# A change to a kernel

A Trainium2 kernel in Tile. Each change is traced through the code before it is run; then its result is given, and at the end why.

## The inputs

The reference program's inputs, by name, type and shape:

~~~text
x: float32 [32, 128, 128]
cond_1024: float32 [32, 128]
L0_cond_Wx: float32 [128, 512]
L0_cond_Wh: float32 [128, 512]
L0_cond_b: float32 [512]
L0_ffn_norm_weight: float32 [128]
L0_ffn_router_w: float32 [8, 128]
L0_ffn_sw1: float32 [128, 512]
L0_ffn_sb1: float32 [512]
L0_ffn_sw2: float32 [512, 128]
L0_ffn_sb2: float32 [128]
L0_ffn_ew1: float32 [8, 128, 512]
L0_ffn_eb1: float32 [8, 512]
L0_ffn_ew2: float32 [8, 512, 128]
L0_ffn_eb2: float32 [8, 128]
~~~

## The kernel

This version passes the check below. Parts that the changes do not touch are left out, as marked.

~~~python
from contextlib import ExitStack
from bisect import bisect_right
import numpy as np
import concourse.bacc as bacc
import concourse.bass as bass
import concourse.tile as _tile
from concourse import mybir
from concourse._compat import with_exitstack
from concourse.bass_utils import run_bass_kernel_spmd
from concourse.masks import make_identity, make_upper_triangular
F32 = mybir.dt.float32
F16 = mybir.dt.float16
I32 = mybir.dt.int32
AF = mybir.ActivationFunctionType
ALU = mybir.AluOpType
AX = mybir.AxisListType
N, T, D, H, E = 32, 128, 128, 512, 8
TPT = 4
NT = T // TPT
WS = 64.0
IWS = 1.0 / WS
FS = 16.0
IYS = 1.0 / (FS * FS)
W1, W2, B2, B1, WF = 1024, 0, 2048, 2176, 2184
RL = 2184
HOP = {
    ("DVE", "DVE"): 128, ("DVE", "ACT"): 130, ("ACT", "DVE"): 148, ("ACT", "ACT"): 130,
    ("DVE", "PE"): 150, ("ACT", "PE"): 160, ("PE", "ACT"): 198, ("PE", "DVE"): 198,
    ("DVE", "POOL"): 155, ("POOL", "DVE"): 80, ("ACT", "POOL"): 160, ("POOL", "ACT"): 80,
    ("POOL", "POOL"): 100, ("PE", "PE"): 0,
}
VERBOSE = False
WGAP, WFRAC = 250, 0.5
NL1, NYO, NZ = 2, 1, 3
TAIL, TL1 = (0, 1, 2), 2
PLAN = (("s", 8), ("s", 9), ("s", 8), ("s", 6), ("d", 1))
# ... lines 37 to 43 stand in the diff
NW = 5
NXB = 4
FINE = 1
class Op:
    __slots__ = ("eng", "start", "end", "fn", "lat", "seq")
class Sched:
    def __init__(self):
        self.busy = {}
        self.ops = []
    def _slot(self, eng, t, cost):
        iv = self.busy.setdefault(eng, [])
        k = max(bisect_right(iv, (t, 0)) - 1, 0)
        while k < len(iv):
            s, e = iv[k]
            if t + cost <= s:
                return t
            t = max(t, e)
            k += 1
        return t
    def hold(self, res, t0, t1):
        iv = self.busy.setdefault(res, [])
        iv.insert(bisect_right(iv, (t0, t1)), (t0, t1))
    @staticmethod
    def ready(eng, deps, war=(), after=0):
        r = after
        for d in deps:
            r = max(r, d.end + d.lat + HOP.get((d.eng, eng), 60))
        for d in war:
            r = max(r, d.end + d.lat + (0 if d.eng == eng else HOP.get((d.eng, eng), 60)))
        return r
    def op(self, eng, cost, fn, deps=(), war=(), lat=0, after=0, also=()):
        return self.any([(eng, cost, fn)], deps, war, lat, after, also)
    def any(self, alts, deps=(), war=(), lat=0, after=0, also=()):
        best = None
        for eng, cost, fn in alts:
            t = self.ready(eng, deps, war, after)
            while True:
                t1 = self._slot(eng, t, cost)
                for r in also:
                    t1 = self._slot(r, t1, cost)
# ... lines 84 to 86 left out
            if best is None or t + cost < best[0]:
                best = (t + cost, t, eng, cost, fn)
        _, t, eng, cost, fn = best
        o = Op()
        o.eng, o.start, o.end, o.fn, o.lat, o.seq = eng, t, t + cost, fn, lat, len(self.ops)
        self.hold(eng, t, t + cost)
        for r in also:
            self.hold(r, t, t + cost)
        self.ops.append(o)
        return o
    def dma(self, fn, nbytes, deps=(), war=(), sp=475, hw=450, n=1, rate=360, after=0):
        o = self.op("SP", sp * n, fn, deps, war, after=after)
        x = int(nbytes / rate)
        t = self._slot("DE", o.end - sp + hw + 650, x)
        self.hold("DE", t, t + x)
        o.lat = t + x + 900 - o.end
        return o
    def emit(self):
        for o in sorted(self.ops, key=lambda o: (o.start, o.seq)):
            o.fn()
@with_exitstack
def kernel_body(ctx, tc, x, cond, wx, wh, lb, nw, rw, sw1, sb1, sw2, sb2, ew1, eb1, ew2, eb2, out):
    nc = tc.nc
    S = Sched()
    for e in ("PE", "ACT", "DVE", "POOL", "SP"):
        S.hold(e, 0, 560)
    cp = ctx.enter_context(tc.tile_pool(name="cp", bufs=1))
    pp = ctx.enter_context(tc.tile_pool(name="pp", bufs=1, space=bass.MemoryType.PSUM))
    def sb(shape, dt, name):
        return cp.tile(shape, dt, name=name)
    def ring(n, shape, dt, name):
        return [cp.tile(shape, dt, name=f"{name}{i}") for i in range(n)]
    ident = sb([128, 128], F32, "ident")
    ident16 = sb([128, 128], F16, "ident16")
    ones16 = sb([128, 128], F16, "ones16")
# ... lines 122 to 125 left out
    lraw = ring(2, [128, 512], F32, "lraw")
    lbraw = sb([4, 128], F32, "lbraw")
    lsel = sb([36, 4], F32, "lsel")
    selx = sb([36, TPT, 3, N], F16, "selx")
    sely = sb([36, 128], F16, "sely")
# ... lines 131 to 136 left out
    RC = RL + (1024 if FULL else 0)
    recf = sb([128, E + 1, RC // 2], F32, "rec")
    rec = recf.bitcast(F16)
# ... lines 140 to 145 left out
    live = {}
    def tl(name, i, shape, dt, bufs=4):
# ... lines 148 to 159 left out
    def hl(t): return hl2(t // TPT)[:, t % TPT, :]
# ... lines 161 to 163 left out
    XB = [b.rearrange("p a b -> p (a b)")[:, 0:TPT * 3 * N].rearrange("p (s g n) -> p s g n", s=TPT, g=3) for b in XBF]
    YB = YBF.rearrange("p a (b n) -> p (a b) n", n=N)
# ... lines 166 to 206 left out
    def split(dsth, dstl, src, dep, war=(), n=512, scale=WS):
        c2 = int(69 + 0.52 * n)
        o1 = S.any([
            ("DVE", c2, lambda: nc.vector.tensor_scalar(dsth, src, scale, None, ALU.mult)),
            ("ACT", int(93 + 0.83 * n), lambda: nc.scalar.activation(dsth, src, AF.Copy, scale=scale)),
        ], [dep])
        o2 = S.op("DVE", int(69 + 1.03 * n),
                  lambda: nc.vector.scalar_tensor_tensor(dstl, src, scale, dsth, ALU.mult, ALU.subtract), [dep, o1])
        return [o1, o2]
# ... lines 216 to 220 left out
            hi.append(S.op(*(("DVE", 202, lambda s_=s_: nc.vector.tensor_scalar(dst[:, 0, s_], src[:, s_], WS, None, ALU.mult)) if alts == "D" else
                             ("ACT", 307, lambda s_=s_: nc.scalar.activation(dst[:, 0, s_], src[:, s_], AF.Copy, scale=WS))), [o]))
        for h, (d, s_) in zip(hi, ((0, slice(0, 256)), (1, slice(256, 512)))):
            lo.append(S.op("DVE", 335, lambda s_=s_: nc.vector.scalar_tensor_tensor(dst[:, 1, s_], src[:, s_], WS, dst[:, 0, s_], ALU.mult, ALU.subtract), [h]))
# ... lines 225 to 230 left out
    o_x0t = S.op("PE", 110 * CD, lambda: nc.tensor.transpose(P0, xall[:, 0, :], ident), [o_x[0], o_id])
    o_x0h = S.op("ACT", 160, lambda: nc.scalar.activation(xTl(0)[:, 0, 0, :], P0, AF.Copy), [o_x0t])
    o_x0l = S.op("DVE", 202, lambda: nc.vector.tensor_tensor(xTl(0)[:, 0, 1, :], P0, xTl(0)[:, 0, 0, :], ALU.subtract), [o_x0h])
    H0 = YO[0][:, 0:N]
    o_h0t = S.op("PE", 60 * CD, lambda: nc.tensor.transpose(H0, craw, ident[0:N, 0:N]), [o_c, o_id])
# ... lines 236 to 238 left out
        o_h0h = S.op("DVE", 102, lambda: nc.vector.tensor_copy(hh(-1), H0), [o_h0t])
        o_h0l = S.op("DVE", 102, lambda: nc.vector.tensor_tensor(hl(-1), H0, hh(-1), ALU.subtract), [o_h0h])
        o_lbh = S.op("DVE", 135, lambda: nc.vector.tensor_scalar(lb16[0:4, :], lbraw, WS, None, ALU.mult), [o_lb, o_init])
        o_lbs = S.op("DVE", 202, lambda: nc.vector.scalar_tensor_tensor(lb16[32:36, :], lbraw, WS, lb16[0:4, :], ALU.mult, ALU.subtract), [o_lbh])
# ... lines 243 to 246 left out
    zuse = {}
# ... lines 248 to 254 left out
    def xgroup(g):
        use = sum((o_xuse.get(j, []) for j in range(4 * g - 8, 4 * g - 4)), [])
        r_, x_ = xr(g), xTl(g)
        parts = [(1, 2), (2, 4)] if g == 0 else [(0, 2), (2, 4)]
        los = []
# ... lines 260 to 264 left out
            hi = S.any([("DVE", 68 + 67 * n, lambda a=a, b=b, src=src: nc.vector.tensor_copy(r_[:, a:b, 0, :], src)),
                        ("ACT", 95 + 106 * n, lambda a=a, b=b, src=src: nc.scalar.activation(r_[:, a:b, 0, :], src, AF.Copy))],
                       [o_x[4 * g + a]], o_xd.get(g - 2, []))
            lo = S.op("DVE", 69 + 133 * n, lambda a=a, b=b, src=src: nc.vector.tensor_tensor(r_[:, a:b, 1, :], src, r_[:, a:b, 0, :], ALU.subtract),
                      [hi], o_xd.get(g - 2, []))
# ... lines 270 to 281 left out
    def prefetch(j):
        xt = xTl(j // 4)[:, j % 4]
        X, Y = XB[j % 2], YB[:, (j % 4) * 4:(j % 4) * 4 + 4, :]
        pdeps = o_xt[j] + [o_lbs, o_sel] + o_wxs
        wy = [o_tanhg[j - 1]] if j % 4 == 0 and j else [o_pre[j - 1][-1]] if j else []
        def part(g, s0, s1):
# ... lines 288 to 294 left out
        by = lambda: nc.tensor.matmul(Y, lhsT=lb16, rhs=sely, start=j % 4 == 0, stop=False, skip_group_check=True)
# ... lines 296 to 300 left out
        else:
            mms.append(S.op("PE", 164, bx, pdeps, war))
            for g in range(3):
                mms.append(S.op("PE", 168, part(g, 0, 4), pdeps, war + mms))
            mms.append(S.op("PE", 224, lambda: (by(), part(3, 0, 4)()), pdeps, wy, also=("Y",)))
        o_xuse[j] = mms
        o_pre[j] = mms
    def prefetch_rest():
        xt = xTl(0)[:, 0]
        for g in range(4):
            def fn(g=g):
                for a, b in X3:
                    nc.tensor.matmul(YB[:, 1:4, :] if g == 3 else XB[0][:, 1:4, g, :], lhsT=wxl[:, a, g * 128:g * 128 + 128],
                                     rhs=xt[:, b, N:128], start=False, stop=False, skip_group_check=True)
            o_pre[0].append(S.op("PE", 250, fn, o_pre[0], o_sig[0] + [o_tanhg[0]], also=("Y",) if g == 3 else ()))
    made = {}
    def mk(name, t, inst, *old):
        inst = inst.ins
        made.setdefault((name, t), []).append(inst)
        for n, k in old:
            for i in made.get((n, k), ()):
                tc.declare_no_dep(inst, i, reason="ordered through the recurrence")
    def mm(o, l, r, stop):
        return nc.tensor.matmul(o, lhsT=l, rhs=r, start=False, stop=stop, skip_group_check=True)
# ... lines 325 to 329 left out
    def lstm_step(j, s):
# ... lines 331 to 337 left out
        def lo_fn(gs):
            def fn():
                for g in gs:
                    cs = slice(g * 128, g * 128 + 128)
                    mk('p1', t, mm(dst(j, s, g), whl[:, 0, cs], hl(t - 1), True))
            return fn
        p0 = S.op("PE", 205, hi_fn, [hh_d] + o_whs, o_pre[j])
        p1 = S.op("PE", 27, lo_fn((3,)), [hl_d, p0])
        p2 = S.op("PE", 81, lo_fn((0, 1, 2)), [hl_d, p1])
        a0 = S.op("ACT", 78, lambda: mk('a0', t, nc.scalar.activation(gt(t)[:, 2, :], dst(j, s, 3), AF.Tanh, scale=IWS), ('a0', t - 4)), [p1], war_gt.get(t - 2, []))
        a1 = S.op("ACT", 105, lambda: mk('a1', t, nc.scalar.activation(gt(t)[:, 0:2, :], XB[j % 2][:, s, 0:2, :], AF.Sigmoid, scale=IWS), ('a1', t - 4)), [p2], war_gt.get(t - 2, []))
        a2 = S.op("ACT", 78, lambda: mk('a2', t, nc.scalar.activation(gt(t)[:, 4, :], XB[j % 2][:, s, 2, :], AF.Sigmoid, scale=IWS), ('a2', t - 4)), [p2], war_gt.get(t - 2, []))
        d0 = S.op("DVE", 135, lambda: nc.vector.tensor_tensor(prod(t), gt(t)[:, 0:2, :], gt(t)[:, 2:4, :], ALU.mult), [a0, a1, c_prev])
        d1 = S.op("DVE", 102, lambda: nc.vector.tensor_tensor(gt(t + 1)[:, 3, :], prod(t)[:, 0, :], prod(t)[:, 1, :], ALU.add), [d0])
        a3 = S.op("ACT", 120, lambda: mk('a3', t, nc.scalar.activation(tnh(t), gt(t + 1)[:, 3, :], AF.Tanh), ('a3', t - 4)), [d1])
        d2 = S.op("DVE", 102, lambda: mk('d2', t, nc.vector.tensor_tensor(hh(t), gt(t)[:, 4, :], tnh(t), ALU.mult), *[('p0', t - 15 + i) for i in range(2)]), [a3, a2], [])
        d3 = S.op("DVE", 102, lambda: nc.vector.tensor_tensor(h32(t), gt(t)[:, 4, :], tnh(t), ALU.mult), [a3, a2])
        d4 = S.op("DVE", 102, lambda: mk('d4', t, nc.vector.tensor_tensor(hl(t), h32(t), hh(t), ALU.subtract), *[('p1', t - 15 + i) for i in range(2)]), [d2, d3], [])
        war_gt[t] = [d0, d3, a3]
        o_tanhg[j] = a0
        S.hold("Y", p1.start - 30, a0.end + 170)
        o_sig.setdefault(j, []).extend([a1, a2])
        c_prev, hh_d, hl_d = d1, d2, d4
        o_hs.setdefault(j, []).append(d4)
    o_xt[0] = [o_x0h, o_x0l]
    prefetch(0)
    for j in range(NT):
# ... lines 365 to 371 left out
        elif j % 8 == 4:
# ... lines 373 to 376 left out
            prefetch(j + 1)
    lstm_end = o_hs[NT - 1][-1].end
    for i, b in enumerate(TAIL):
        bank = XBF[b] if b < 2 else YBF
        (L1F if i < TL1 else YOF).append(bank if i < TL1 else bank[:, 0, :])
        (p_use if i < TL1 else y_use)[(len(L1F) if i < TL1 else len(YOF)) - 1] = {"zr": o_sig[NT - 1] + o_sig[NT - 2] + [o_tanhg[NT - 1]]}
    first = o_wxs + o_whs
    rwu = {-2: first, -1: first}
    def rec_w(e, which, k):
        src = (sw1 if e == E else ew1[e]) if which == 0 else (sw2 if e == E else ew2[e])
        stg = wraw[k % 4]
        if which == 0:
            o = ld(stg, src, 262144, (), rwu.get(k - 4, []))
            b = W1
# ... lines 391 to 397 stand in the diff
                                      ("ACT", 518, lambda: nc.scalar.activation(f, stg, AF.Copy, scale=FS))], [o])]
        return rwu[k]
    o_nw = dma(lambda: nc.sync.dma_start(nwb, nw[None, :].to_broadcast([128, D])), 65536)
    o_rr = ld(rraw, rw, 4096)
    o_b1 = dma(lambda: (nc.sync.dma_start(b1raw[0:E, :], eb1), nc.sync.dma_start(b1raw[E:E + 1, :], sb1[None, :])), 20000, n=2)
    def b2_fn():
        nc.sync.dma_start(b2raw[0:E, :], eb2)
        nc.sync.dma_start(b2raw[E:E + 1, :], sb2[None, :])
    o_b2 = dma(b2_fn, 9000, n=2)
    o_i16 = S.op("ACT", 200, lambda: nc.scalar.activation(ident16, ident, AF.Copy), [o_id])
    o_rwT = S.op("PE", 60, lambda: nc.tensor.transpose(M1[:, 0:E], rraw, ident[0:E, 0:E]), [o_rr, o_id])
    o_rwc = S.op("DVE", 80, lambda: nc.vector.tensor_copy(rwf, M1[:, 0:E]), [o_rwT])
    o_rws = split(rwt[:, 0, :], rwt[:, 1, :], rwf, o_rwc, n=8)
    o_zb2 = S.op("POOL", 1000, lambda: nc.gpsimd.memset(rec[:, :, B2:B1], 0.0))
# ... lines 412 to 414 left out
    o_b1t = S.op("PE", 240, b1t_fn, [o_b1, o_id])
    o_b1c = S.op("DVE", 120, lambda: nc.vector.tensor_scalar(
        rec[:, :, B1:WF].bitcast(F32), M1[:, 128:192].rearrange("p (c e) -> p e c", c=4)[:, 0:E + 1, :], FS, None, ALU.mult), [o_b1t])
    o_b2h = split(b2hl[:, 0, :], b2hl[:, 1, :], b2raw, o_b2, n=128, scale=FS * FS)
    def b2m_fn():
        for r in range(2):
            nc.sync.dma_start(rec[32 * r:32 * r + 1, :, B2:B1], b2hl[:, r, :])
# ... lines 422 to 424 left out
    for e in [E] + list(range(E)):
        o_rec[e] = rec_w(e, 0, kk) + rec_w(e, 1, kk + 1) + [o_b1c, o_b2s]
        kk += 2
    st = ring(4, [128, 8], F32, "st")
    n32 = ring(2, [128, D], F32, "n32")
    row = sb([128, NT, 2, D], F16, "row")
    xT = sb([128, NT, 2, 128], F16, "xT")
    prob = ring(3, [128, KB, E], F32, "prob")
    tk = ring(2, [128, 5, KB, E], F32, "tk")
    tv = ring(2, [128, 6, KB], F32, "tv")
    m12 = ring(2, [128, KB, E], F16, "m12")
    zr = ring(NZ, [128, 4, 128], F32, "zr")
    zh = ring(NZ, [128, 4, 128], F16, "zh")
# ... lines 438 to 470 stand in the diff
    def consts_fn():
# ... lines 472 to 481 stand in the diff
        zs = []
        for b0 in range(0, NB_[c], LG):
            n = min(LG, NB_[c] - b0)
            zs.append(dma(lambda b0=b0, n=n: nc.sync.dma_start(
                XS[c][b0 * 128:(b0 + n) * 128, :].rearrange("(p k) d -> p (k d)", p=128), zero[:, 0:n * 256]), n * 65536, [o_k], after=when))
        return zs
    tp_war, tr_war, rt_war, rk_war = [o_b1c], [o_b1c], [], []
    n32_war = {}
    o_tp = {}
    def tstage(j):
        nonlocal tp_war
        s_ = st[j % 4]
        r_, n_ = row[:, j], n32[j % 2]
        def tp_fn():
            for k, h in enumerate((hh2(j), hl2(j))):
                nc.tensor.matmul(M1[:, 0:128], lhsT=h.rearrange("p t n -> p (t n)"), rhs=ident16, start=(k == 0), stop=(k == 1))
        tp = S.op("PE", 112, tp_fn, o_hs[j] + [o_i16], tp_war)
        o_tp[j] = tp
        sq = S.op("ACT", 251, lambda: nc.scalar.activation(junk, M1[:, 0:128], AF.Square, accum_out=s_[:, 0:1]), [tp])
        def rs_fn():
            g = nc.gpsimd
            g.tensor_scalar(s_[:, 1:2], s_[:, 0:1], 1.0 / D, 1e-8, ALU.mult, ALU.add)
            g.tensor_tensor(s_[:, 2:3], s_[:, 1:2], mhalf, ALU.pow)
            g.tensor_tensor(s_[:, 3:4], s_[:, 2:3], s_[:, 2:3], ALU.mult)
            g.tensor_tensor(s_[:, 4:5], s_[:, 3:4], s_[:, 1:2], ALU.mult)
            g.tensor_scalar(s_[:, 5:6], s_[:, 4:5], -0.5, 1.5, ALU.mult, ALU.add)
            g.tensor_tensor(s_[:, 6:7], s_[:, 2:3], s_[:, 5:6], ALU.mult)
        rs = S.op("POOL", 1300, rs_fn, [sq, o_id])
        nm = S.op("DVE", 263, lambda: nc.vector.scalar_tensor_tensor(n_, M1[:, 0:128], s_[:, 6:7], nwb, ALU.mult, ALU.mult), [rs, tp, o_nw], n32_war.get(j - 2, []))
        tp_war = [sq, nm]
        hi = S.any([("DVE", 135, lambda: nc.vector.tensor_copy(r_[:, 0, :], n_)),
                    ("ACT", 200, lambda: nc.scalar.activation(r_[:, 0, :], n_, AF.Copy))], [nm])
        lo = S.op("DVE", 202, lambda: nc.vector.tensor_tensor(r_[:, 1, :], n_, r_[:, 0, :], ALU.subtract), [hi])
        n32_war[j] = [hi, lo]
        return [hi, lo]
    def router(js, rows, pr, row_users, dt):
        nonlocal tr_war, rt_war
        j0, kb = js[0], len(js)
        evs = {}
        if dt:
            o = dma(lambda: nc.sync.dma_start_transpose(out=xT[:, j0:j0 + kb].rearrange("p j h d -> p (j h) d"),
                                                        in_=row[:, j0:j0 + kb].rearrange("p j h d -> p (j h d)")),
                    65536 * kb, sum((rows[j] for j in js), []), sp=1244, hw=625, rate=292)
            evs = {j: o for j in js}
        else:
            for j in js:
# ... lines 528 to 530 left out
                tr = S.op("PE", 112, tr_fn, rows[j] + [o_i16], tr_war)
                evs[j] = S.any([("ACT", 265, lambda j=j: nc.scalar.activation(xT[:, j].rearrange("p h d -> p (h d)"), MTR, AF.Copy)),
                                ("DVE", 200, lambda j=j: nc.vector.tensor_copy(xT[:, j].rearrange("p h d -> p (h d)"), MTR))], [tr])
                tr_war = [evs[j]]
        RT = M1[:, 256:256 + kb * E]
        def rt_fn():
            for i, j in enumerate(js):
                for k, (a, b) in enumerate(((0, 0), (0, 1), (1, 0))):
                    nc.tensor.matmul(RT[:, i * E:i * E + E], lhsT=xT[:, j, a, :], rhs=rwt[:, b, :],
                                     start=(k == 0 and i == 0), stop=(k == 2), skip_group_check=True)
        rt = S.op("PE", 76 * kb, rt_fn, list(evs.values()) + o_rws, rt_war)
        sg = S.op("ACT", 52 + 7 * kb, lambda: nc.scalar.activation(pr.rearrange("p k e -> p (k e)"), RT, AF.Sigmoid, scale=IWS), [rt], row_users)
        rt_war = [sg]
        return evs, sg
    nbatch = [0]
    bwar = {}
    def batch(tiles, i0, sgs, ch, c, dense):
        nonlocal rk_war
        ib = nbatch[0]
        nbatch[0] += 1
# ... lines 551 to 557 stand in the diff
        cost = 69 + n
        def bc(a):
            return a.unsqueeze(2).to_broadcast([128, kb, E])
        revb = rev.unsqueeze(1).to_broadcast([128, kb, E])
        last = list(sgs) + [o_id]
        pw = bwar.get(ib - 2, [])
        def d(fn, c=cost):
            nonlocal last
            o = S.op("DVE", c, fn, last, pw)
            last = [o]
            return o
        d(lambda: v.tensor_reduce(V[:, 0, :], P, AX.X, ALU.max))
        d(lambda: v.tensor_tensor(K[:, 0], P, bc(V[:, 0, :]), ALU.is_equal))
        d(lambda: v.tensor_tensor(K[:, 1], K[:, 0], revb, ALU.mult))
        d(lambda: v.tensor_reduce(V[:, 1, :], K[:, 1], AX.X, ALU.max))
        d(lambda: v.tensor_tensor(M[:, 0], revb, bc(V[:, 1, :]), ALU.is_equal))
        oP = d(lambda: v.scalar_tensor_tensor(K[:, 2], M[:, 0], -2.0, P, ALU.mult, ALU.add))
        d(lambda: v.tensor_reduce(V[:, 2, :], K[:, 2], AX.X, ALU.max))
        d(lambda: v.tensor_tensor(K[:, 3], K[:, 2], bc(V[:, 2, :]), ALU.is_equal))
        d(lambda: v.tensor_tensor(K[:, 4], K[:, 3], revb, ALU.mult))
        d(lambda: v.tensor_reduce(V[:, 3, :], K[:, 4], AX.X, ALU.max))
        oM = d(lambda: v.tensor_tensor(M[:, 1], revb, bc(V[:, 3, :]), ALU.is_equal))
        res = {"P": [oP]}
        use = [oM]
        if not dense:
            omh = d(lambda: v.tensor_tensor(Mh, M[:, 0], M[:, 1], ALU.add))
            RK = M1[:, 384:384 + n]
            CT = M1[:, 384 + n:384 + n + E]
            def rk_fn():
                nc.tensor.matmul(RK, lhsT=tri, rhs=Mh.rearrange("p k e -> p (k e)"), start=True, stop=False, skip_group_check=True)
                for i in range(kb):
                    if i + 1 < kb:
                        nc.tensor.matmul(RK[:, (i + 1) * E:], lhsT=ones16, rhs=Mh[:, i:i + 1, :].to_broadcast([128, kb - 1 - i, E]),
# ... lines 591 to 607 stand in the diff
        d(lambda: v.tensor_tensor(w_all[:, j0:j0 + kb, 0], V[:, 0, :], V[:, 5, :], ALU.mult), 75)
        ow = d(lambda: v.tensor_tensor(w_all[:, j0:j0 + kb, 1], V[:, 2, :], V[:, 5, :], ALU.mult), 75)
        res["w"] = ow
        if dense:
            cb = comb[ib % 2]
            sc = w_all[:, j0, :]
            d(lambda: v.tensor_scalar(K[:, 3, 0, :], M[:, 1, 0, :], sc[:, 1:2], IYS, ALU.mult, ALU.mult))
            d(lambda: v.tensor_scalar(K[:, 4, 0, :], M[:, 0, 0, :], sc[:, 0:1], IYS, ALU.mult, ALU.mult))
            ow = S.op("DVE", cost, lambda: v.tensor_tensor(cb, K[:, 4, 0, :], K[:, 3, 0, :], ALU.add), last, comb_use.get(ib - 2, []))
            comb_use[ib] = []
# ... lines 618 to 631 stand in the diff
        late = front > lstm_end
        ip, P = pick(L1F if late else L1, p_use)
        iy, y = pick(YOF if late else YO, y_use)
        pu, py = p_use.get(ip, {}), y_use.get(iy, {})
        l1, zo = [], []
        b1v = rc[:, b1:b1 + 8].bitcast(F32)
        TRI = ((0, 0), (0, 1), (1, 0))
        for c in range(4):
            def l1_fn(c, ks):
                for k in ks:
                    a, b = TRI[k]
                    nc.tensor.matmul(P[:, c, :], lhsT=rc[:, a * 512 + c * 128 + w1:a * 512 + c * 128 + w1 + 128], rhs=xt[:, b, :],
                                     start=(k == 0 and c == 0), stop=(k == 2), skip_group_check=True)
            for ks in ((0,), (1,), (2,)) if FINE else ((0, 1, 2),):
                l1.append(S.op("PE", 56 * len(ks), lambda c=c, ks=ks: l1_fn(c, ks), list(xdeps) + list(rdeps), pu.get("zr", []) + l1[-1:]))
        for c in range(4):
            zo.append(S.any([("ACT", 251, lambda c=c: nc.scalar.activation(zr_[:, c, :], P[:, c, :], AF.Relu, bias=b1v[:, c:c + 1])),
# ... lines 649 to 655 stand in the diff
                       zo[2 * q:2 * q + 2], pz.get("l2", []))
            lo = S.op("DVE", 335, lambda sl=sl: nc.vector.tensor_tensor(zl_[:, sl, :], zr_[:, sl, :], zh_[:, sl, :], ALU.subtract), [hi], pz.get("l2", []))
# ... lines 658 to 686 stand in the diff
            l1, _, e = unit(xT[:, j], [ev], rec[:, E, :], o_rec[E],
                            [("DVE", 200, lambda y: nc.vector.scalar_tensor_tensor(xall[:, j, :], y, IYS, xall[:, j, :], ALU.mult, ALU.add))],
                            ([o_x[j]], o_xuse0[j]))
            base_op[j] = e
            return l1
        return go
    def dense(j, ev, e, res):
        def go():
            cb = res["comb"]
            l1, _, o = unit(xT[:, j], [ev], rec[:, e, :], o_rec[e],
                            [("DVE", 263, lambda y: nc.vector.scalar_tensor_tensor(xall[:, j, :], y, cb[:, e:e + 1], xall[:, j, :], ALU.mult, ALU.add))],
                            ([base_op[j], res["w"]], []))
            base_op[j] = o
            comb_use[res['ib']].append(o)
            if e == E - 1:
                store(j, o)
            return l1
        return go
# ... lines 705 to 746 stand in the diff
    def blocks(c, ch):
        B = NB_[c]
        thunks = []
        for b0 in range(0, B, LG):
# ... lines 751 to 757 stand in the diff
        def go():
            if q == 0:
                g = gr["g"] = gidx[0]
                gidx[0] += 1
                xt_ = xbT[g % NXB]
                gr["x"] = dma(lambda: nc.sync.dma_start_transpose(out=xt_[:, :, 0:n * 128], in_=XS[c][b0 * 128:(b0 + n) * 128, :]),
# ... lines 764 to 770 stand in the diff
                i = bcount[0]
                bcount[0] += 1
# ... lines 773 to 782 stand in the diff
            if b >= E:
                buse[i] = l2[-1:]
            gr["ev"].append(e)
            gr["l1"] += l1[-1:]
            if q == n - 1:
                guse_x[g] = gr["l1"]
                os_ = dma(lambda: nc.sync.dma_start(YS[c][b0 * 128:(b0 + n) * 128, :].rearrange("(k p) d -> p k d", p=128), y_[:, 0:n, :]),
                          65536 * n, gr["ev"])
                yuse[g] = [os_]
                ch["ys"].append(os_)
            return l1
        return go
    gcount = [0]
    guse = {}
    def combine(c, j, ch):
        i = gcount[0]
        gcount[0] += 1
        g_ = gg[i % 4]
        gs = []
        for a in range(2):
            gs.append(S.op("POOL", 1040, lambda a=a: nc.gpsimd.indirect_dma_start(
                out=g_[:, a, :], out_offset=None, in_=YS[c][:, :],
                in_offset=bass.IndirectOffsetOnAxis(ap=slot_all[:, j, a:a + 1], axis=0)), ch["ys"] + [ch["pos"]], guse.get(i - 4, []), lat=1750))
        c1 = S.op("DVE", 263, lambda: nc.vector.scalar_tensor_tensor(xall[:, j, :], g_[:, 0, :], w_all[:, j, 0:1], xall[:, j, :], ALU.mult, ALU.add), [gs[0], ch["w"][j], base_op[j]])
# ... lines 807 to 816 stand in the diff
    tiles = []
    for c, (mode, k) in enumerate(PLAN):
        j0 = sum(q for _, q in PLAN[:c])
        tiles += [(j0 + i, c, i, mode, k) for i in range(k)]
    chunks = {}
    cur = []
# ... lines 823 to 829 stand in the diff
        ch = chunks[c]
        ch["rows"][j] = tstage(j)
        cur.append(j)
        if mode == "s" and len(cur) < KB and i < k - 1:
            return
        js, kb = cur, len(cur)
        cur = []
# ... lines 837 to 854 stand in the diff
                        out=XS[c][:, :], out_offset=bass.IndirectOffsetOnAxis(ap=slot_all[:, jj, a:a + 1], axis=0),
                        in_=row[:, jj].rearrange("p h d -> p (h d)"), in_offset=None).ins
# ... lines 857 to 873 stand in the diff
    nxt = 0
    while nxt < NT or queue:
        if nxt < NT:
            due = o_hs[max(nxt - LOOK, 0)][-1].end
            if not queue or front >= due or min(q[0] for q in queue) >= due:
                route(*tiles[nxt])
                nxt += 1
                continue
        place_next()
        combine_ready()
    combine_ready()
    WARM = pp.tile([128, 96], F32, name="WARM")
    def wmm(n):
        for _ in range(n):
            nc.tensor.matmul(WARM, lhsT=ones16, rhs=ones16[:, 0:96], start=True, stop=True, skip_group_check=True)
    pe = list(S.busy["PE"])
    end = o_hs[NT - 1][-1].end
    HAM = 3413
    lim = 2 * HAM
    t = o_init.end + 170
    for a, b in pe:
        for cold in (1, 0):
            g0, g1 = (t, min(a, lim)) if cold else (max(t, lim), a)
            if cold and g1 - g0 > 120:
                n = int((g1 - g0 - 40) / 80)
                S.op("PE", 80 * n, lambda n=n: wmm(n), [o_init], after=g0)
            if not cold and g1 < end and g1 - g0 > WGAP:
                n = int(WFRAC * (g1 - g0) / 43)
                S.op("PE", 43 * n, lambda n=n: wmm(n), [o_init], after=g0)
        t = max(t, b)
    if VERBOSE:
        print("lstm end", o_hs[NT - 1][-1].end, "model end", max(o.end + o.lat for o in S.ops))
        for e in ("PE", "ACT", "DVE", "POOL", "SP", "DE"):
# ... lines 907 to 919 left out
~~~

## The check

Each version is built for the chip and then run in the instruction-level simulator with its race detector on. The run must end, and the outputs must be finite and agree with the reference within bounds. A version can fail by a data race, a semaphore race, a deadlock, NaN or inf, wrong values, a read of memory that it has not written, or a refusal by the build. The simulator fills memory that was never written with NaN and refuses most reads of bytes that still belong to an earlier tile. Tile gives a tile its slot at its first write; tiles of one tag take their slots in the order in which the code first writes them, while other ready work may be reordered; a deadlock over slots is found when the kernel is built.

## Change 1, to the kernel above

~~~diff
--- before.py
+++ after.py
@@ -37,7 +37,9 @@
 LOOK = 1
 FULL = True
 F_UNTIL = 245000
-PAT = (1, 1)
+PAT = (2,)
+PATL = (0,)
+SLK = 500
 DT = (1, 0)
 KB = 4
 LG = 4
@@ -391,7 +393,12 @@
         else:
             o = dma(lambda: nc.sync.dma_start(stg.rearrange("p (c o) -> p c o", c=4), src.rearrange("(c p) o -> p c o", p=128)), 262144, (), rwu.get(k - 4, []))
             b = W2
-        rwu[k] = split(rec[:, e, b:b + 512], rec[:, e, b + 512:b + 1024], stg, o, scale=FS)
+        r = rec[:, e, b:b + 1024]
+        if which:
+            r = r.rearrange("p (q h n) -> p q h n", q=2, h=2)
+            rwu[k] = split(r[:, :, 0, :], r[:, :, 1, :], stg.rearrange("p (q n) -> p q n", q=2), o, scale=FS)
+        else:
+            rwu[k] = split(r[:, 0:512], r[:, 512:1024], stg, o, scale=FS)
         if which and FULL:
             f = rec[:, e, WF:RC].bitcast(F32)
             rwu[k] = rwu[k] + [S.any([("DVE", 335, lambda: nc.vector.tensor_scalar(f, stg, FS, None, ALU.mult)),
@@ -438,33 +445,37 @@
     zl = ring(NZ, [128, 4, 128], F16, "zl")
     w_all = sb([128, NT, 2], F32, "w_all")
     comb = ring(2, [128, E], F32, "comb")
-    nbase = ring(3, [128, E], F32, "nbase")
-    nb0 = sb([128, E], F32, "nb0")
-    dk = sb([128, E], F32, "dk")
-    thr = sb([128, E], F32, "thr")
+    sta0 = sb([128, 5, E], F32, "sta0")
+    ia0 = sb([128, E], F32, "ia0")
+    stt = ring(3, [128, 5, E], F32, "stt")
     tri = sb([128, 128], F16, "tri")
     SCH = [(c, k) for c, (m, k) in enumerate(PLAN) if m == "s"]
     NB_ = {c: 2 * k + 7 for c, k in SCH}
     MB = max(NB_.values(), default=9) - E
     KM = max([k for _, k in SCH], default=1)
-    biota = sb([1, MB, E], F32, "biota")
+    biota = sb([1, MB], F32, "biota")
     one8 = sb([128, E], F32, "one8")
     zero = sb([128, LG * 256], F16, "zero")
     dm = sb([1, 1], F32, "dm")
-    msel = {c: sb([128, 2, k, E], F32, f"msel{c}") for c, (m, k) in enumerate(PLAN)}
-    rkall = {c: sb([128, k, E], F32, f"rkall{c}") for c, k in SCH}
-    prod8 = sb([128, 2, KM, E], F32, "prod8")
-    posf = sb([128, 2, KM], F32, "posf")
+    msel = ring(2, [128, 2, KB, E], F32, "msel")
+    rkall = ring(2, [128, KB, E], F32, "rkall")
+    rg = ring(2, [128, KB, E], F32, "rg")
+    NBT = {c: -(-k // KB) for c, k in SCH}
+    iaall = {c: sb([128, NBT[c], E], F32, f"ia{c}") for c, _ in SCH}
+    prod8 = ring(2, [128, 2, KB, E], F32, "prod8")
+    posf = ring(2, [128, 2, KB], F32, "posf")
     slot_all = sb([128, NT, 2], I32, "slot_all")
     wbuf = ring(NW, [128, RL // 2], F32, "wbuf")
     xbT = ring(NXB, [128, 2, LG * 128], F16, "xbT")
     yb = ring(3, [128, LG, D], F32, "yb")
     gg = ring(4, [128, 2, D], F32, "gg")
     tabi = {c: sb([1, NB_[c] - E], I32, f"tabi{c}") for c, _ in SCH}
-    tsi = sb([128, 2, E], I32, "tsi")
-    tsf = sb([128, 4, E], F32, "tsf")
-    tsg = sb([1, MB, E], F32, "tsg")
+    MT = max(NBT.values(), default=1)
+    tsi = ring(2, [128, 2, E], I32, "tsi")
+    tsf = ring(2, [128, 5, E], F32, "tsf")
+    tsg = sb([1, MB, MT * E], F32, "tsg")
     tsb = sb([1, MB], F32, "tsb")
+    tbi = sb([1, MB], I32, "tbi")
     dp = ctx.enter_context(tc.tile_pool(name="dp", bufs=1, space=bass.MemoryType.DRAM))
     XS = {c: dp.tile([NB_[c] * 128, 2 * D], F16, name=f"XS{c}") for c, _ in SCH}
     YS = {c: dp.tile([NB_[c] * 128, D], F32, name=f"YS{c}") for c, _ in SCH}
@@ -472,10 +483,10 @@
         g = nc.gpsimd
         g.memset(zero, 0.0)
         make_upper_triangular(nc, tri, 1.0, diag=False)
-        g.iota(nb0, [[128, E]], base=0, channel_multiplier=0, allow_small_or_imprecise_dtypes=True)
-        g.iota(thr, [[128, E]], base=128, channel_multiplier=0, allow_small_or_imprecise_dtypes=True)
-        g.iota(dk, [[-128, E]], base=896, channel_multiplier=0, allow_small_or_imprecise_dtypes=True)
-        g.iota(biota, [[1, MB], [0, E]], base=0, channel_multiplier=0, allow_small_or_imprecise_dtypes=True)
+        for r, (base, step) in enumerate(((0, 0), (0, 128), (0, 128), (1, 0), (128, 128))):
+            g.iota(sta0[:, r, :], [[step, E]], base=base, channel_multiplier=0, allow_small_or_imprecise_dtypes=True)
+        g.memset(ia0, float(E))
+        g.iota(biota, [[1, MB]], base=E, channel_multiplier=0, allow_small_or_imprecise_dtypes=True)
         g.memset(one8, 1.0)
     o_k = S.op("POOL", 3200, consts_fn)
     def zfill(c, when):
@@ -551,7 +562,7 @@
         kb = len(tiles)
         j0 = tiles[0]
         P = prob[ib % 3][:, 0:kb, :]
-        K, V, M = tk[ib % 2][:, :, 0:kb, :], tv[ib % 2][:, :, 0:kb], msel[c][:, :, i0:i0 + kb, :]
+        K, V, M = tk[ib % 2][:, :, 0:kb, :], tv[ib % 2][:, :, 0:kb], msel[ib % 2][:, :, 0:kb, :]
         Mh = m12[ib % 2][:, 0:kb, :]
         v = nc.vector
         n = kb * E
@@ -591,17 +602,44 @@
                                          start=False, stop=False, skip_group_check=True)
                     nc.tensor.matmul(CT, lhsT=ones16, rhs=Mh[:, i, :], start=False, stop=(i == kb - 1), skip_group_check=True)
             rk = S.op("PE", 52 * kb, rk_fn, [omh, o_k], rk_war + pw)
-            nin, nout = ch["nb"], nbase[ib % 3]
-            R = rkall[c][:, i0:i0 + kb, :]
-            oR = S.op("DVE", cost, lambda: v.tensor_tensor(R, RK.rearrange("p (k e) -> p k e", e=E),
-                                                          nin.unsqueeze(1).to_broadcast([128, kb, E]), ALU.add), [rk, ch["nb_op"]])
-            oN = S.op("DVE", 77, lambda: v.tensor_tensor(nout, CT, nin, ALU.add), [rk, ch["nb_op"]], nb_use.get(ib - 3, []))
+            si, so = ch["state"], stt[ib % 3]
+            IAi, IA = ch["ia"], iaall[c][:, ch["nbt"], :]
+            ch["nbt"] += 1
+            R = rkall[ib % 2][:, 0:kb, :]
+            G, pr, pf = rg[ib % 2][:, 0:kb, :], prod8[ib % 2][:, :, 0:kb, :], posf[ib % 2][:, :, 0:kb]
+            ti, tf = tsi[ib % 2], tsf[ib % 2]
+            CNT, OFF, COF, X1, THR = range(5)
+            prev = ch["st_op"]
+            def kbc(a):
+                return a.unsqueeze(1).to_broadcast([128, kb, E])
+            last = [rk] + prev
+            oR = d(lambda: v.tensor_tensor(R, RK.rearrange("p (k e) -> p k e", e=E), kbc(si[:, COF, :]), ALU.add))
+            last = [rk] + prev
+            d(lambda: v.scalar_tensor_tensor(ti[:, 0, :], CT, -1.0, si[:, CNT, :], ALU.add, ALU.add), 77)
+            oN = S.op("DVE", 77, lambda: v.tensor_tensor(so[:, CNT, :], CT, si[:, CNT, :], ALU.add), [rk] + prev)
+            d(lambda: v.tensor_single_scalar(ti[:, 1, :], ti[:, 0, :], 7, ALU.arith_shift_right), 77)
+            d(lambda: v.tensor_scalar(so[:, X1, :], ti[:, 1, :], 1.0, 1.0, ALU.add, ALU.max), 77)
+            d(lambda: v.tensor_tensor(tf[:, 0, :], so[:, X1, :], si[:, X1, :], ALU.subtract), 77)
+            d(lambda: v.tensor_tensor_scan(tf[:, 1, :], one8, tf[:, 0, :], 0.0, ALU.mult, ALU.add), 80)
+            oI = d(lambda: v.tensor_tensor(IA, tf[:, 1, :], IAi[:, E - 1:E].to_broadcast([128, E]), ALU.add), 77)
+            d(lambda: v.tensor_tensor(tf[:, 2, :], IA, so[:, X1, :], ALU.subtract), 77)
+            oD = d(lambda: v.scalar_tensor_tensor(tf[:, 3, :], tf[:, 2, :], 128.0, si[:, OFF, :], ALU.mult, ALU.subtract), 77)
+            G0 = S.op("DVE", cost, lambda: v.tensor_tensor(G, R, kbc(si[:, THR, :]), ALU.is_ge), [oR] + prev)
+            last = [G0, oD]
+            d(lambda: v.tensor_tensor(G, G, kbc(tf[:, 3, :]), ALU.mult))
+            d(lambda: v.tensor_tensor(R, R, G, ALU.add))
+            d(lambda: v.tensor_tensor(pr, M, R.unsqueeze(1).to_broadcast([128, 2, kb, E]), ALU.mult), 69 + 2 * n)
+            d(lambda: v.tensor_reduce(pf, pr, AX.X, ALU.add), 69 + 2 * n)
+            res["pos"] = d(lambda: v.tensor_copy(slot_all[:, j0:j0 + kb, :].rearrange("p k a -> p a k"), pf), 80)
+            last = [oD]
+            d(lambda: v.scalar_tensor_tensor(tf[:, 4, :], tf[:, 0, :], 0.0, tf[:, 3, :], ALU.is_gt, ALU.mult), 77)
+            oO = d(lambda: v.tensor_tensor(so[:, OFF, :], si[:, OFF, :], tf[:, 4, :], ALU.add), 77)
+            oC = S.op("DVE", 77, lambda: v.tensor_tensor(so[:, COF, :], so[:, CNT, :], so[:, OFF, :], ALU.add), [oO, oN])
+            oT = S.op("DVE", 77, lambda: v.scalar_tensor_tensor(so[:, THR, :], so[:, X1, :], 128.0, so[:, OFF, :], ALU.mult, ALU.add), [oO])
             rk_war = [oR, oN]
-            nb_use[ib - 1] = [oR, oN]
-            nb_use[ib] = []
-            ch["nb"], ch["nb_op"] = nout, oN
-            ch["sel"] += [oR, oN, oM]
-            use += [rk]
+            ch["state"], ch["ia"] = so, IA
+            ch["st_op"] = [oC, oT, oI]
+            use += [rk, res["pos"], oT]
         last = [oM]
         d(lambda: v.scalar_tensor_tensor(V[:, 4, :], V[:, 0, :], 1e-6, V[:, 2, :], ALU.add, ALU.add), 75)
         d(lambda: v.reciprocal(V[:, 5, :], V[:, 4, :]), 80)
@@ -618,14 +656,14 @@
             res["w"], res["comb"], res["ib"] = ow, cb, ib
         bwar[ib] = use + [ow]
         return res
-    nb_use, comb_use = {}, {}
+    comb_use = {}
     queue = []
     front = 0
     ucount = [0]
     def unit(xt, xdeps, rc, rdeps, evac, evdeps, part=None):
-        full = mode_of() if part is None else part
-        off = W1 if part else 0
-        w1, b2, b1, wf = W1 - off, B2 - off, B1 - off, WF - off
+        m = mode_of() if part is None else part
+        off = 512 * m if part else 0
+        w1, b2, b1 = W1 - off, B2 - off, B1 - off
         u = ucount[0]
         ucount[0] += 1
         zr_, zh_, zl_, pz = zr[u % NZ], zh[u % NZ], zl[u % NZ], zuse.get(u - NZ, {})
@@ -649,7 +687,7 @@
                              ("DVE", 263, lambda c=c: nc.vector.tensor_scalar(zr_[:, c, :], P[:, c, :], b1v[:, c:c + 1], 0.0, ALU.add, ALU.max))],
                             l1[-1:], pz.get("hl", []) + zo[-1:]))
         los = []
-        for q in range(0 if full else 2):
+        for q in range(m, 2):
             sl = slice(2 * q, 2 * q + 2)
             hi = S.any([("DVE", 202, lambda sl=sl: nc.vector.tensor_copy(zh_[:, sl, :], zr_[:, sl, :])),
                         ("ACT", 307, lambda sl=sl: nc.scalar.activation(zh_[:, sl, :], zr_[:, sl, :], AF.Copy))],
@@ -658,29 +696,31 @@
             los += [hi, lo]
         l2 = []
         for c in range(4):
-            def mm2(c, k):
+            q, full = c // 2, c // 2 < m
+            def mm2(c, k, q=q, full=full):
                 if full:
-                    nc.tensor.matmul(y, lhsT=zr_[:, c, :], rhs=rc[:, wf:wf + 1024].bitcast(F32)[:, c * 128:c * 128 + 128],
-                                     start=(c == 0), stop=False, skip_group_check=True)
+                    o = WF - off + q * 512 + c % 2 * 256
+                    nc.tensor.matmul(y, lhsT=zr_[:, c, :], rhs=rc[:, o:o + 256].bitcast(F32), start=(c == 0), stop=False, skip_group_check=True)
                 else:
-                    a, b = ((zh_, W2), (zh_, W2 + 512), (zl_, W2))[k]
-                    nc.tensor.matmul(y, lhsT=a[:, c, :], rhs=rc[:, b + c * 128:b + c * 128 + 128],
-                                     start=(k == 0 and c == 0), stop=False, skip_group_check=True)
+                    o = q * 512 - off + c % 2 * 128
+                    a, b = ((zh_, o), (zh_, o + 256), (zl_, o))[k]
+                    nc.tensor.matmul(y, lhsT=a[:, c, :], rhs=rc[:, b:b + 128], start=(k == 0 and c == 0), stop=False, skip_group_check=True)
             for ks in ((0,),) if full else ((0,), (1,), (2,)) if FINE else ((0, 1, 2),):
                 if full:
                     dd = [zo[c]]
                 else:
-                    dd = los[2 * (c // 2):2 * (c // 2) + (2 if 2 in ks else 1)]
-                l2.append(S.op("PE", 218 if full else 56 * len(ks), lambda c=c, ks=ks: [mm2(c, k) for k in ks], dd + list(rdeps), py.get("ev", []) + l2[-1:]))
+                    dd = los[2 * (q - m):2 * (q - m) + (2 if 2 in ks else 1)]
+                l2.append(S.op("PE", 218 if full else 56 * len(ks), lambda c=c, ks=ks, f=mm2: [f(c, k) for k in ks], dd + list(rdeps), py.get("ev", []) + l2[-1:]))
         l2.append(S.op("PE", 56, lambda: nc.tensor.matmul(y, lhsT=ones16, rhs=rc[:, b2:b2 + 128], start=False, stop=True, skip_group_check=True),
                        list(rdeps), l2[-1:]))
         p_use[ip] = {"zr": zo}
-        zuse[u] = {"hl": l2[-1:] if full else los, "l2": l2[-1:]}
+        zuse[u] = {"hl": (l2[-1:] if m else []) + los, "l2": l2[-1:]}
         ev = S.any([(e, c, (lambda f=f: f(y))) for e, c, f in evac], [l2[-1]] + list(evdeps[0]), evdeps[1])
         y_use[iy] = {"ev": [ev]}
         return l1, l2, ev
     def mode_of():
-        return FULL and front < F_UNTIL and bool(PAT[ucount[0] % len(PAT)])
+        p = PAT if front < F_UNTIL else PATL
+        return p[ucount[0] % len(p)]
     base_op = {}
     def shared(j, ev):
         def go():
@@ -705,42 +745,25 @@
     def store(j, o):
         dma(lambda: nc.sync.dma_start(out[:, TPT * j:TPT * j + TPT, :].rearrange("n t d -> t n d"), xall[:, j, :]), 65536, [o], sp=650, hw=625)
     pos_war = []
-    def dispatch(c, j0, k, ch):
+    def table(c, ch):
         nonlocal pos_war
         v = nc.vector
-        B = NB_[c] - E
-        bio = biota[:, 0:B, :]
-        M, R = msel[c], rkall[c]
-        pr, pf = prod8[:, :, 0:k, :], posf[:, :, 0:k]
-        G, Q = pr[:, 0], pr[:, 1]
-        nb, ti = ch["nb"], tabi[c]
-        Gb, Bf = tsg[:, 0:B, :], tsb[:, 0:B]
-        last = list(ch["sel"]) + [o_k]
+        B, w = NB_[c] - E, NBT[c] * E
+        ti = tabi[c]
+        Gb, Bf, Bi = tsg[:, 0:B, 0:w], tsb[:, 0:B], tbi[:, 0:B]
+        last = ch["st_op"] + [o_k]
         war = list(pos_war)
         def d(fn, cst):
             nonlocal last
             last = [S.op("DVE", cst, fn, last, war)]
             return last[0]
-        def kbc(a):
-            return a.unsqueeze(1).to_broadcast([128, k, E])
-        d(lambda: v.scalar_tensor_tensor(tsi[:, 0, :], nb, -1.0, nb0, ALU.add, ALU.subtract), 77)
-        d(lambda: v.tensor_single_scalar(tsi[:, 1, :], tsi[:, 0, :], 7, ALU.arith_shift_right), 77)
-        d(lambda: v.tensor_scalar(tsf[:, 0, :], tsi[:, 1, :], 0.0, None, ALU.max), 77)
-        oc = d(lambda: v.tensor_tensor_scan(tsf[:, 1, :], one8, tsf[:, 0, :], 0.0, ALU.mult, ALU.add), 80)
-        d(lambda: v.tensor_tensor(tsf[:, 2, :], tsf[:, 1, :], tsf[:, 0, :], ALU.subtract), 77)
-        d(lambda: v.scalar_tensor_tensor(tsf[:, 3, :], tsf[:, 2, :], 128.0, dk, ALU.mult, ALU.add), 77)
-        d(lambda: v.tensor_tensor(G, R, kbc(thr), ALU.is_ge), 69 + 8 * k)
-        d(lambda: v.tensor_tensor(Q, G, kbc(tsf[:, 3, :]), ALU.mult), 69 + 8 * k)
-        d(lambda: v.tensor_tensor(R, R, Q, ALU.add), 69 + 8 * k)
-        d(lambda: v.tensor_tensor(pr, M, R.unsqueeze(1).to_broadcast([128, 2, k, E]), ALU.mult), 69 + 16 * k)
-        d(lambda: v.tensor_reduce(pf, pr, AX.X, ALU.add), 69 + 16 * k)
-        op_ = d(lambda: v.tensor_copy(slot_all[:, j0:j0 + k, :].rearrange("p k a -> p a k"), pf), 69 + 2 * k)
-        last = [oc]
-        d(lambda: v.tensor_tensor(Gb, tsf[0:1, 1, :].unsqueeze(1).to_broadcast([1, B, E]), bio, ALU.is_le), 69 + 8 * B)
-        d(lambda: v.tensor_reduce(Bf, Gb, AX.X, ALU.add), 69 + 8 * B)
-        ot = d(lambda: v.tensor_scalar(ti, Bf, float(E - 1), None, ALU.min), 69 + B)
-        pos_war = [op_, ot]
-        return op_, ot
+        ia = iaall[c][0:1].rearrange("p t e -> p (t e)").unsqueeze(1).to_broadcast([1, B, w])
+        d(lambda: v.tensor_tensor(Gb, ia, biota[:, 0:B].unsqueeze(2).to_broadcast([1, B, w]), ALU.is_le), 69 + w * B)
+        d(lambda: v.tensor_reduce(Bf, Gb, AX.X, ALU.add), 69 + w * B)
+        d(lambda: v.tensor_copy(Bi, Bf), 69 + B)
+        ot = d(lambda: v.tensor_single_scalar(ti, Bi, E - 1, ALU.bitwise_and), 69 + B)
+        pos_war = [ot]
+        return ot
     bcount = [0]
     buse, yuse, guse_x = {}, {}, {}
     gidx = [0]
@@ -751,7 +774,7 @@
             n = min(LG, B - b0)
             gr = {"ev": [], "l1": []}
             for q in range(n):
-                thunks.append((b0 + q, block(c, b0, q, n, gr, ch)))
+                thunks.append((b0 + q, block(c, b0, q, n, gr, ch), gr))
         return thunks
     def block(c, b0, q, n, gr, ch):
         b = b0 + q
@@ -764,7 +787,7 @@
                               65536 * n, ch["scat"], guse_x.get(g - NXB, []), sp=1244 if n > 1 else 1175, hw=625, rate=292)
             g = gr["g"]
             xt_, y_ = xbT[g % NXB], yb[g % 3]
-            full = mode_of()
+            m = mode_of()
             if b < E:
                 rc, rd, part = rec[:, b, :], o_rec[b], None
             else:
@@ -773,10 +796,10 @@
                 w_ = wbuf[i % NW]
                 def ldw():
                     r = nc.values_load(tabi[c][0:1, b - E:b - E + 1], [mybir.EngineType.SP], min_val=0, max_val=E - 1,
-                                       skip_runtime_bounds_check_because="the table is a count of comparisons with 8 sums, cut at 7")
-                    nc.sync.dma_start(w_, recf[:, bass.ds(r, 1), (W1 if full else 0) // 2:(RC if full else RL) // 2].rearrange("p o r -> p (o r)"))
+                                       skip_runtime_bounds_check_because="the low three bits of a count")
+                    nc.sync.dma_start(w_, recf[:, bass.ds(r, 1), 256 * m:256 * m + RL // 2].rearrange("p o r -> p (o r)"))
                 ow = dma(ldw, 559000, [ch["tw"]] + sum((o_rec[e] for e in range(E)), []), buse.get(i - NW, []), sp=1042, hw=1017)
-                rc, rd, part = w_.bitcast(F16), [ow], full
+                rc, rd, part = w_.bitcast(F16), [ow], m
             l1, l2, e = unit(xt_[:, :, q * 128:q * 128 + 128], [gr["x"]], rc, rd,
                              [("ACT", 160, lambda y: nc.scalar.activation(y_[:, q, :], y, AF.Copy, scale=IYS)),
                               ("DVE", 202, lambda y: nc.vector.tensor_scalar(y_[:, q, :], y, IYS, None, ALU.mult))], ([], yuse.get(g - 3, [])), part)
@@ -807,10 +830,27 @@
         c2 = S.op("DVE", 263, lambda: nc.vector.scalar_tensor_tensor(xall[:, j, :], g_[:, 1, :], w_all[:, j, 1:2], xall[:, j, :], ALU.mult, ALU.add), [gs[1], c1])
         guse[i] = [c1, c2]
         store(j, c2)
+    def dyn_est():
+        i = bcount[0]
+        t = max([o.end for o in buse.get(i - NW, [])] + [0])
+        t = S._slot("SP", max(t, front - 15000), 1042)
+        return S._slot("DE", t + 1667, 1553) + 2453
+    def open_(q):
+        g = gidx[0]
+        return q[4] is None or "g" in q[4][1] or (q[4][0] == 0 and all(g - r < 0 or g - r in guse_x for r in (NXB, 3)))
     def place_next():
         nonlocal front
-        rdy = [q for q in queue if q[0] <= front]
-        q = min(rdy, key=lambda q: q[1]) if rdy else min(queue, key=lambda q: (q[0], q[1]))
+        can = [q for q in queue if open_(q)]
+        rdy = [q for q in can if q[0] <= front]
+        st = [q for q in rdy if q[3] == 0]
+        dy = [q for q in rdy if q[3] == 1]
+        key = lambda q: q[1]
+        if st and dy:
+            q = min(dy, key=key) if dyn_est() <= front + SLK else min(st, key=key)
+        elif rdy:
+            q = min(rdy, key=key)
+        else:
+            q = min(can, key=lambda q: (q[0], q[1]))
         queue.remove(q)
         l1 = q[2]()
         front = max(front, l1[0].start)
@@ -823,7 +863,7 @@
     def route(j, c, i, mode, k):
         nonlocal cur
         if i == 0:
-            chunks[c] = {"nb": nb0, "nb_op": o_k, "sel": [], "scat": [], "w": {}, "ys": [], "rows": {}, "k": k,
+            chunks[c] = {"state": sta0, "ia": ia0, "nbt": 0, "st_op": [o_k], "scat": [], "w": {}, "ys": [], "rows": {}, "k": k,
                          "left": NB_.get(c, 0), "tiles": range(j, j + k)}
             if mode == "s":
                 chunks[c]["zero"] = zfill(c, front)
@@ -837,18 +877,16 @@
         ib = nbatch[0]
         evs, sg = router(js, ch["rows"], prob[ib % 3][:, 0:kb, :], bwar.get(ib - 3, []), DT[0] if mode == "s" else DT[1])
         for q in js:
-            queue.append((evs[q].end + evs[q].lat + 200, 100 + q, shared(q, evs[q])))
+            queue.append((evs[q].end + evs[q].lat + 200, 100 + q, shared(q, evs[q]), 0, None))
         res = batch(js, i + 1 - kb, [sg], ch, c, mode == "d")
         if mode == "d":
             for e in range(E):
-                queue.append((max(evs[j].end + evs[j].lat, res["w"].end) + 200, 300 + j, dense(j, evs[j], e, res)))
+                queue.append((max(evs[j].end + evs[j].lat, res["w"].end) + 200, 300 + j, dense(j, evs[j], e, res), 0, None))
             return
         for q in js:
             ch["w"][q] = res["w"]
-        if i < k - 1:
-            return
-        ch["pos"], ch["tw"] = dispatch(c, j - k + 1, k, ch)
-        for jj in ch["tiles"]:
+        ch["pos"] = res["pos"]
+        for jj in js:
             for a in range(2):
                 def sc_fn(jj=jj, a=a):
                     z = nc.gpsimd.indirect_dma_start(
@@ -857,17 +895,20 @@
                     tc.declare_no_dep(z, group=f"xs{c}", reason="other rows")
                     tc.add_to_no_dep_group(f"xs{c}", z)
                     nc.gpsimd.memset(dm, 0.0)
-                ch["scat"].append(S.op("POOL", 1080, sc_fn, [ch["pos"]] + ch["rows"][jj] + ch["zero"], lat=1750))
+                ch["scat"].append(S.op("POOL", 1080, sc_fn, [res["pos"]] + ch["rows"][jj] + ch["zero"], lat=1750))
+        if i < k - 1:
+            return
+        ch["tw"] = table(c, ch)
         rdy = max(o.end + o.lat for o in ch["scat"]) + 3500
-        for b, f in blocks(c, ch):
+        for b, f, gr in blocks(c, ch):
             def go(f=f, ch=ch):
                 r = f()
                 ch["left"] -= 1
                 return r
-            queue.append((rdy, 10 + c, go))
+            queue.append((rdy, 10 + c, go, int(b >= E), (b % LG, gr)))
     def combine_ready():
         for c, ch in chunks.items():
-            if c in NB_ and ch["left"] == 0 and "out" not in ch and all(j in base_op for j in ch["tiles"]) and "pos" in ch:
+            if c in NB_ and ch["left"] == 0 and "out" not in ch and all(j in base_op for j in ch["tiles"]) and "tw" in ch:
                 ch["out"] = True
                 for j in ch["tiles"]:
                     combine(c, j, ch)
~~~

### Trace

1. The hunks, in order.
- `PAT = (2,)`, `PATL = (0,)`, `SLK`: the mode `m` is now 2 or 0.
- `rec_w`: W2 hi/lo layout in `rec` becomes (q h n).
- New SBUF tiles: `sta0`, `ia0`, rings `stt`, `msel`, `rkall`, `rg`, `prod8`, `posf`, `tsi`, `tsf`, and `iaall`, `tbi`.
- `consts_fn`: iotas for `sta0`, `biota`; memset `ia0`.
- `batch`: slots computed per batch, state in `stt[ib % 3]`.
- `unit`: offsets `512 * m`, new `mm2`.
- `dispatch` becomes `table`, which writes `tabi`.
- `blocks`/`block`: `gr` passed on, `ldw` window, `part = m`.
- `place_next`: `open_`, `dyn_est`, new choice of order.
- `route`: scatters issued per batch; queue entries have five fields.

2. W2 layout. `r = rec[:, e, 0:1024]` as q=2, h=2, n=256. `stg` columns are (c o), so half q holds c = 2q, 2q+1. Hi lands at q*512 + (c%2)*128, lo 256 further. For m=0, `o = q * 512 - off + c % 2 * 128` gives 0, 128, 512, 640, and `o + 256` gives 256, 384, 768, 896. These match. The copy `f` reads `stg`, whose layout is unchanged.

3. m=2, static record: `part` is None, off=0, `full` holds for all c. `o = WF + q*512 + c%2*256` gives 2184, 2440, 2696, 2952, ending at 3208 = RC; these are the old F32 columns c*128. Dynamic record: off=1024, `ldw` reads F32 columns 512 to 1604, the end of `recf` (RC//2 = 1604). `o` starts at 1160, byte 2320, 4-aligned. For m=0, `part = 0` is not None, so m=0, off=0, window 0:1092. Both windows equal the old ones. `range(m, 2)` is empty at m=2, and `los` is then not indexed. `f=mm2` binds q and full per c.

4. Initial state. Rows of `sta0`: CNT=0, OFF=COF=128e, X1=1, THR=128+128e; `ia0`=8. Per batch, X1 = max(((cnt-1)>>7)+1, 1) is the block count. At cnt=0 the value -1 shifts to -1, giving max(0,1)=1; this shift on an I32 `tsi` computed the same quantity in `dispatch`. `tf0` = new blocks, `IA` = its inclusive scan plus the previous `IA[:, 7]`. The first new block has index IA - tf0.

5. Slot arithmetic. R = RK + COF = r + OFF, r being the rank within the expert. THR = 128*X1 + OFF, so G = (r >= 128*X1old). `tf3` = 128*(IA - X1new) - OFF, so a spilled slot is r + 128*(IA - X1new) = 128*(IA - tf0) + (r - 128*X1old). Trip 1, expert 0 count 300: X1=3, tf0=2, IA=10; r=128 gives slot 1024 (block 8), r=299 gives 1195. Then OFF=896, THR=1280. Trip 2: r=300 gives 1196, unspilled; r=384 spills into fresh blocks. With tf0=0, OFF is kept by the `is_gt` mask. Several new blocks in one batch are contiguous, so this closes.

6. Bounds. A chunk has 256k assignments; the sum of max(ceil(cnt/128),1) is at most 2k+7 (seven blocks over 2k at most, since the total is a multiple of 128 and the padding of the eight experts is under 8*128). That equals `NB_`, so slots stay inside `XS`.

7. `table`. For block b = 8+i, it counts entries (t,e) of `iaall` with IA <= b. The sequence is non-decreasing, so the count is t*8+e of the owner, and `& 7` gives e. Example of step 5: b=8, IA[0,0]=10, count 0, expert 0. Unused blocks count w = 8*NBT, giving 0, in range. Is every row of `iaall[c]` written? k=8, 9, 8, 6 give 2, 3, 2, 2 batches, equal to `NBT`. `tsg` is [1,17,24], `Gb` fits. `bitwise_and` runs I32 to I32 after the copy into `tbi`; the Trainium skill, "DVE: scalar operands, raw-bit mode, write accounting and state across instructions", states AND is exact in raw-bit mode. How the builder encodes the immediate 7 is not printed.

8. Emission order in `batch`. `emit` sorts by modelled start, and Tile orders by emitted order, so each hazard needs a model edge or a placement that gives the right order. Writers of `so`: `oN` (deps rk, prev), X1, `oO`, `oC`, `oT`. Readers of the same `stt` slot as `si`, in batch ib-2: oR, the `ti[:, 0, :]` and `tf[:, 0, :]` ops, G0, oD, oO, oN. `pw = bwar[ib-2]` holds `pos` and `oT`, which follow oR, G0, oD and oO. `oN` has no `war`, but `rk` takes `rk_war + pw`, so `oN` and `G0` follow them through `rk`, also across chunk starts. `M`, `R`, `G`, `pr`, `pf`, `ti`, `tf` of parity ib-2 are all behind `pos` or `oT`.

9. Does `rk_war = [oR, oN]` cover the third PSUM reader, the `ti[:, 0, :]` op reading `CT`? It shares `[rk] + prev` with oR and oN and is placed between them. Costs are `69 + n` for oR (101 for a batch of four tiles) and 77 for both others; it takes the earliest 77 gap, and `oN` takes a later one. So it starts before `oN`, and the next `rk` follows it. `prev` = [oC, oT, oI] covers CNT (via oC), X1, OFF, THR. `table` depends on the last oI, which chains through `prev` to earlier ones.

10. Scatters. They now read `slot_all` per batch behind `res["pos"]` and `ch["zero"]`; rows are distinct by step 5, so the no-dep group stays true. `combine` depends on `ch["pos"]` of the last batch and `ch["ys"]`, which follows all scatters.

11. Block order. `open_` admits q>0 only after its group has `"g"`. A new group g opens only when g-4 and g-3 are in `guse_x`. That entry is set only at `q == n - 1`. Can q=n-1 be placed before a middle q? NB_ = 23, 25, 23, 19; b0 = 0, 4 are static and b0 >= 8 dynamic, so a group has one class, one key and one `rdy`. `min` takes the first in list order, so q runs 0..n-1 in sequence. Thus `xbT[g % 4]` and `yb[g % 3]` get `guse_x` and `yuse` edges, both set in the same branch.

12. Can `can` be empty? If g is blocked, g-3 or g-4 is open and unfinished, and its remaining members pass `"g" in q[4][1]`. `min(can)` has an entry. `wbuf` reuse follows `bcount` at placement with `buse[i - NW]` already set. `zuse` "hl" keeps the last `l2` when `zr` feeds the matmul.

13. Space: per-chunk `msel`/`rkall` (about 3 KiB per partition) give way to rings and a larger `tsg` (1632 bytes) of similar total; the full sum cannot be formed. `nb_use`, `dk`, `thr` have no printed use left.

14. Weighing. Layout, slot arithmetic, table and ring reuse all close. The riskiest new access is reuse of `xbT` and `yb` under interleaved static and dynamic groups, closed by `g - r in guse_x for r in (NXB, 3)`; next is the `CT` read, closed by placement order. Remaining doubt lies in the builder's handling of the AND immediate and the iota steps of 0. A pass is expected.

Verdict before the run: it passes the check (chance of passing: 77 in 100).

### Result

The version deadlocked.

~~~text
DeadlockException: Deadlock detected!
Tile ia0_144 (needed by I-1573, InstTensorTensor from kernel.py::624) is waiting for a slot of tag 'ia0' (without tag= or offset=, a tile's tag is its name) of pool 'cp' (bufs=1); all of that tag's slots are held by ia0_129.
If the tiles on a line above must be live at the same time, raise bufs= for their tag or give some of them another tag.
  line 958, in kernel: with _tile.TileContext(nc) as tc:
~~~

## Why change 1 failed

Another version passed the same check. Against the failing version:

~~~diff
--- before.py
+++ after.py
@@ -461,7 +461,7 @@
     rkall = ring(2, [128, KB, E], F32, "rkall")
     rg = ring(2, [128, KB, E], F32, "rg")
     NBT = {c: -(-k // KB) for c, k in SCH}
-    iaall = {c: sb([128, NBT[c], E], F32, f"ia{c}") for c, _ in SCH}
+    iaall = {c: sb([128, NBT[c], E], F32, f"iab{c}") for c, _ in SCH}
     prod8 = ring(2, [128, 2, KB, E], F32, "prod8")
     posf = ring(2, [128, 2, KB], F32, "posf")
     slot_all = sb([128, NT, 2], I32, "slot_all")
~~~

The fault is a name collision in pool `cp`. The change adds `ia0 = sb([128, E], F32, "ia0")` and `iaall = {c: sb(..., f"ia{c}") ...}`. PLAN's first entry is "s", so c=0 also yields "ia0". The message states the rule: without tag= or offset=, a tile's tag is its name. `cp` has `bufs=1`, so both tiles share one slot.

`g.memset(ia0, float(E))` writes first and takes the slot; that tile is ia0_129, the holder in the message. In chunk 0's first batch `IAi` is `ia0` and `IA` is `iaall[0][:, 0, :]`, ia0_144. The instruction `v.tensor_tensor(IA, tf[:, 1, :], IAi[:, E - 1:E].to_broadcast([128, E]), ALU.add)`, line 624 by its hunk's header and so I-1573, is the first write of `IA` and needs the slot. It also reads `ia0`, which cannot be released before its readers finish; the first batches of chunks 1, 2 and 3 read it too, through `"ia": ia0`. The instruction waits on itself under every schedule. The passing kernel had no such pair: `nb0` stood beside `nbase`, `msel{c}` and `rkall{c}`, all distinct names.

The repair renames the tiles to `f"iab{c}"`, giving each its own tag and slot: a cure.

On a chip. The build stops while the instructions are being ordered, so no program exists and nothing reaches a chip.

The trace in hindsight. Step 1 listed "`ia0`" and "`iaall`" as separate new tiles by their Python variables and never expanded the name strings. Step 4 set "`ia0`=8" and step 7 asked "Is every row of `iaall[c]` written?", both assuming two separate buffers. Step 8 checked ring reuse for `stt`, `msel` and the rest, but no step visited tags. Expanding `f"ia{c}"` for c = 0, 1, 2, 3 gives ia0 to ia3, and the first equals the printed `"ia0"`; `cp` is printed with `bufs=1`, and the `oI` line reads one tile while writing the other. Step 14's "ring reuse all close" therefore missed the only slot conflict. The trace's offsets 2184 to 2952, slots 1024 and 1195, `NB_` 23, 25, 23, 19 and `tsg` 1632 bytes recount correctly. Its doubts about the AND immediate and zero iota steps concern lines that the passing version keeps.

To carry over. When a change adds tiles to a `bufs=1` pool, expand every formatted name such as `f"ia{c}"` over its loop values and compare the strings with all other names in that pool. In one SBUF or PSUM pool, two tiles with one name, without tag= or offset= and with `bufs=1`, share one slot, and the build deadlocks if both must be live at once.
